# A change to a kernel

A Trainium2 kernel in raw Bass. Each change is traced through the code before it is run; then its result is given, and at the end why.

## The inputs

From the reference program:

~~~python
kernel_name = 'mk_adaln_d1_jaxref_r4_a8c630'
_drawn_inputs = setup_inputs
def setup_inputs(seed: int=0):
    np.random.seed(seed)
    _w = jnp.asarray
    def _L0_attn_setup():
        import jax, jax.numpy as jnp
        import numpy as np
        B, S, DIM = (2, 512, 256)
        H, DH = (16, 64)
        WIN = 128
        key = jax.random.key(seed)
        k1, k2, k3 = jax.random.split(key, 3)
        x = jax.random.normal(k1, (B, S, DIM), dtype=jnp.float32)
        Wqkv = jax.random.normal(k2, (DIM, 3 * H * DH), dtype=jnp.float32) * DIM ** (-0.5)
        Wout = jax.random.normal(k3, (H * DH, DIM), dtype=jnp.float32) * (H * DH) ** (-0.5)
        return {'x': x, 'Wqkv': Wqkv, 'Wout': Wout}
    _L0_attn_in = _L0_attn_setup()
    def _L0_ffn_setup():
        import math
        import jax, jax.numpy as jnp
        import numpy as np
        B, L, D, FF, E, K = (4, 512, 256, 1024, 8, 2)
        CAPACITY_FACTOR = 1.25
        T = B * L
        CAP = math.ceil(CAPACITY_FACTOR * T * K / E)
        key = jax.random.key(seed)
        ks = jax.random.split(key, 7)
        return {'h': jax.random.normal(ks[0], (B, L, D), dtype=jnp.float32), 'gate_w': 0.02 * jax.random.normal(ks[1], (E, D), dtype=jnp.float32), 'gate_b': jnp.zeros((E,), dtype=jnp.float32), 'W1': 0.02 * jax.random.normal(ks[2], (E, D, FF), dtype=jnp.float32), 'b1': jnp.zeros((E, FF), dtype=jnp.float32), 'W2': 0.02 * jax.random.normal(ks[3], (E, FF, D), dtype=jnp.float32), 'b2': jnp.zeros((E, D), dtype=jnp.float32)}
    _L0_ffn_in = _L0_ffn_setup()
    _L0_c = _w((lambda *s: np.random.randn(*s).astype(np.float32) * 0.05)(2, 256))
    _L0_wmod = _w((lambda *s: np.random.randn(*s).astype(np.float32) * 0.05)(256, 6 * 256) * 256 ** (-0.5))
    _d = {'L0_attn_x': _L0_attn_in['x'], 'L0_attn_Wqkv': _L0_attn_in['Wqkv'], 'L0_attn_Wout': _L0_attn_in['Wout'], 'L0_ffn_gate_w': _L0_ffn_in['gate_w'], 'L0_ffn_gate_b': _L0_ffn_in['gate_b'], 'L0_ffn_W1': _L0_ffn_in['W1'], 'L0_ffn_b1': _L0_ffn_in['b1'], 'L0_ffn_W2': _L0_ffn_in['W2'], 'L0_ffn_b2': _L0_ffn_in['b2'], 'L0_c': _L0_c, 'L0_wmod': _L0_wmod}
    _x0 = _d['L0_attn_x']
    _d['L0_attn_x'] = jax.random.normal(jax.random.fold_in(jax.random.key(seed), 1), (2, 2048, 256), dtype=_x0.dtype)
    del _x0
    return _d
def setup_inputs(seed=0):
    import zlib
    import numpy as np
    out = dict(_drawn_inputs(seed))
    spreads = {'L0_ffn_gate_b': (0.0, 0.8), 'L0_ffn_b1': (0.0, 0.8), 'L0_ffn_b2': (0.0, 0.8)}
    factors = {'L0_ffn_gate_w': 5.811, 'L0_ffn_W1': 7.522, 'L0_ffn_W2': 6.024}
    for name, (base, spread) in spreads.items():
        noise = np.random.default_rng([zlib.crc32(name.encode()), seed]).standard_normal(out[name].shape)
        drawn = base * np.exp(spread * noise) if base else spread * noise
        out[name] = jnp.asarray(drawn.astype(out[name].dtype))
    for name, factor in factors.items():
        out[name] = (out[name] * factor).astype(out[name].dtype)
    return out
~~~

## The kernel

This version passes the check below. Parts that the changes do not touch are left out, as marked.

~~~python
from contextlib import ExitStack
import concourse.bass as bass
from concourse import mybir
ALU = mybir.AluOpType
ACT = mybir.ActivationFunctionType
AX = mybir.AxisListType
F32 = mybir.dt.float32
F16 = mybir.dt.float16
BF16 = mybir.dt.bfloat16
I32 = mybir.dt.int32
U32 = mybir.dt.uint32
W_SCALE = 64.0
SPLIT_PRODUCTS = ((0, 0), (0, 1), (1, 0))
MASKED = -3.0e38
P = 128
D = 256
KD = D // P
H, DH = 16, 64
PAIRS = H // 2
INNER = H * DH
CHUNK = 512
TILES = CHUNK // P
FF, E, K = 1024, 8, 2
# ... lines 24 to 30 left out
def build(nc, x_in, wqkv_in, wout_in, gate_w, gate_b, w1_in, b1_in, w2_in, b2_in, c_in, wmod_in, out):
    B, S, _ = x_in.shape
    T = B * S
    NT = T // P
    NC = T // CHUNK
    CPB = S // CHUNK
# ... lines 37 to 49 left out
    with whole:
# ... lines 51 to 69 left out
        def stand_ge(eng, *waits):
            ready = [(s, v if isinstance(v, int) else eng.compute_val(v)) for s, v in waits]
            if not all(isinstance(v, int) for _, v in ready):
# ... lines 73 to 75 left out
        def load_expert(sp, dst, e):
            sp.dma_start(dst[:, 0, :].rearrange("p (k n) -> p k n", k=KD),
                         w1v[bass.ds(e, 1)].rearrange("e p k n -> (e p) k n")).then_inc(w_loaded, 16)
            sp.dma_start(dst[:, 1, :].rearrange("p (f n) -> p f n", f=FT),
                         w2v[bass.ds(e, 1)].rearrange("e p f n -> (e p) f n")).then_inc(w_loaded, 16)
        def at_least(eng, s, value):
            if not isinstance(value, int) or value > 0:
                eng.wait_ge(s, value)
        attn_stack = ExitStack()
        with attn_stack:
            sb = alloc(attn_stack)
            ps = lambda name, shape, dt: attn_stack.enter_context(nc.psum_tensor(name, shape, dt))
# ... lines 88 to 93 left out
            attn = sb("attn", [P, PAIRS, 2, CHUNK], F16)
            prob = sb("prob", [P, 2, TILES, P], F32)
            prob16 = sb("prob16", [P, 2, 2, TILES, P], F16)
            probT = sb("probT", [P, 2, 2 * TILES, P], F16)
            probT_cur = sb("probT_cur", [P, 2, 2 * TILES, P], F16)
            probT_prev = sb("probT_prev", [P, 2, 2 * TILES, P], F16)
            xn = sb("xn", [P, TILES, D], F32)
            h32 = sb("h32", [P, KD, CHUNK], F32)
            h2 = sb("h2", [P, TILES, D], F32)
            packed = sb("packed", [P, TILES, ROW], F16)
            token_no = sb("token_no", [P, NT], F32)
            h2T = sb("h2T", [P, 2, KD, CHUNK], F16)
            gated = sb("gated", [P, 2, D], F32)
            empty_row = sb("empty_row", [P, ROW], F16)
            zero_row = sb("zero_row", [P, 2, D], F32)
            identf = sb("identf", [P, P], F32)
            onesf = sb("onesf", [P, P], F32)
            ones16 = sb("ones16", [P, P], F16)
# ... lines 112 to 119 stand in the diff
            modcol = sb("modcol", [P, 4, B], F32)
            gwT = sb("gwT", [P, KD, E], F32)
            gate16 = sb("gate16", [P, KD, 2, E], F16)
            gbB = sb("gbB", [P, E], F32)
            expert_no = sb("expert_no", [P, E], F32)
            choice_base = sb("choice_base", [P, TILES, K], F32)
            half_neg = sb("half_neg", [P, TILES], F32)
            rowmax = sb("rowmax", [P, 2, TILES], F32)
            negmax = sb("negmax", [P, 2, TILES], F32)
            rowsum = sb("rowsum", [P, 2, TILES], F32)
            rinv = sb("rinv", [P, 2, TILES], F32)
            stats = [sb(f"stats{i}", [P, TILES, 6], F32) for i in range(2)]
            meanvar = [sb(f"meanvar{i}", [P, TILES, 2], F32) for i in range(2)]
            rstd = [sb(f"rstd{i}", [P, 2, TILES], F32) for i in range(2)]
            logit = sb("logit", [P, TILES, E], F32)
            lmax = sb("lmax", [P, TILES], F32)
            lsum = sb("lsum", [P, 2, TILES], F32)
            top = sb("top", [P, TILES, 8], F32)
# ... lines 138 to 147 left out
            score = [ps(f"score{i}", [P, TILES, 2 * P], F32) for i in range(2)]
            pt = ps("pt", [P, 2 * TILES, P], F16)
            pv = ps("pv", [P, CHUNK], F32)
# ... lines 151 to 157 left out
            def stage_dst(i, part):
                return wqkv[:, :, part, i * INNER:(i + 1) * INNER] if i < 3 else wout[:, :, part, :]
# ... lines 160 to 169 left out
            def norm_rows(dve, tile0, dst, mv, rs, rs_sem, xn_sem, n):
                dve.wait_ge(rs_sem, n)
                for s in range(TILES):
                    op = dve.tensor_scalar(dst[:, s, :], x[:, tile0 + s, :], mv[:, s, 0:1], rs[:, 1, s:s + 1],
# ... lines 174 to 180 left out
            with nc.Block() as block:
                @block.sync
                def _(sp):
                    for b in range(B):
                        sp.dma_start(cT[:, :, b], c_in[b].rearrange("(k p) -> p k", p=P), allow_slow_non_contiguous=True)\
                          .then_inc(small_loaded, 16)
                    sp.dma_start(wmod, wmod_in.rearrange("(k p) n -> p k n", p=P)).then_inc(small_loaded, 16)
                    for kd in range(KD):
                        sp.dma_start(gwT[:, kd, :], gate_w[:, kd * P:(kd + 1) * P].rearrange("e p -> p e"),
                                     allow_slow_non_contiguous=True).then_inc(small_loaded, 16)
                    sp.dma_start(gbB[:], gate_b.partition_broadcast(P)).then_inc(small_loaded, 16)
                    xt = x_rows.rearrange("(t p) d -> p t d", p=P)
                    sp.dma_start(x[:, 0:TILES, :], xt[:, 0:TILES, :]).then_inc(x0_loaded, 16)
                    for i in range(4):
                        sp.dma_start(stage_view[i], stage_src[i]).then_inc(stage_loaded[i], 16)
                    sp.dma_start(x[:, TILES:, :], xt[:, TILES:, :]).then_inc(x_loaded, 16)
                    sp.dma_start(b1T[:].rearrange("p e f -> p (e f)"), b1_in.rearrange("e (f p) -> p (e f)", p=P),
                                 allow_slow_non_contiguous=True).then_inc(b1_loaded, 16)
                @block.gpsimd
                def _(pool):
                    pool.memset(onesf[:], 1.0)
                    pool.memset(identf[:], 0.0)
                    pool.memset(keys_cur[:], 1.0).then_inc(consts, 1)
                    pool.wait_ge(consts, 1)
                    pool.affine_select(out=identf[:], in_=identf[:], pattern=[[-1, P]], compare_op=ALU.not_equal,
                                       fill=1.0, base=0, channel_multiplier=1)
                    pool.affine_select(out=above[:], in_=onesf[:], pattern=[[1, P]], compare_op=ALU.is_gt,
                                       fill=0.0, base=0, channel_multiplier=-1)
                    pool.affine_select(out=keys_cur[:], in_=keys_cur[:], pattern=[[1, P]], compare_op=ALU.is_ge,
                                       fill=0.0, base=0, channel_multiplier=-1)
                    pool.iota(token_no[:], pattern=[[P, NT]], base=0, channel_multiplier=1, allow_small_or_imprecise_dtypes=True)
                    pool.iota(expert_no[:], pattern=[[1, E]], base=0, channel_multiplier=0,
                              allow_small_or_imprecise_dtypes=True).then_inc(consts, 1)
                    reciprocal_std(pool, meanvar[0], rstd[0], ln_mv, ln_var, ln_rstd, 1)
                    for i in range(2, 4):
                        pool.wait_ge(split_hi, i + 1)
                        pool.tensor_tensor(stage_dst(i, 1), stage_view[i], stage_dst(i, 0), ALU.subtract).then_inc(split_lo, 1)
# ... lines 218 to 229 stand in the diff
                    dve.memset(half_neg[:], -0.5)
                    dve.wait_ge(consts, 2)
                    dve.tensor_copy(ident16[:], identf[:])
                    dve.tensor_copy(ones16[:], onesf[:])
                    dve.tensor_copy(above16[:], above[:])
                    dve.wait_ge(exp_c, 1)
                    dve.tensor_scalar(silT[:, 1, :], silT[:, 0, :], 1.0, None, ALU.add).then_inc(sil, 1)
                    dve.wait_ge(sil, 1)
                    dve.reciprocal(silT[:, 2, :], silT[:, 1, :]).then_inc(sil, 1)
                    dve.wait_ge(sil, 2)
                    dve.tensor_tensor(silT[:, 0, :], silT[:, 2, :], cT[:].rearrange("p k b -> p (k b)"), ALU.mult).then_inc(sil, 1)
                    dve.wait_ge(sil, 3)
                    dve.tensor_copy(silB[:], silT[:, 0, :].unsqueeze(2).to_broadcast([P, KD * B, P])).then_inc(sil_b, 1)
                    dve.tensor_scalar(gate16[:, :, 0, :], gwT[:], W_SCALE, None, ALU.mult).then_inc(sil, 1)
                    dve.wait_ge(sil, 4)
                    dve.scalar_tensor_tensor(gate16[:, :, 1, :], gwT[:], W_SCALE, gate16[:, :, 0, :], ALU.mult, ALU.subtract)
                    dve.wait_ge(x0_loaded, 16)
                    norm_stats(dve, 0, stats[0], meanvar[0], ln_stat, ln_mv, 1)
# ... lines 248 to 256 left out
                    for b in range(B):
                        dve.wait_ge(mod_mm, 2 + b)
                        ga, gb = score[b][:, 0:1, :], score[b][:, 3:4, :]
                        dve.tensor_copy(modrow[:, b, 1:2, :], score[b][:, 1:2, :])
                        dve.tensor_scalar(modrow[:, b, 2:3, :], score[b][:, 2:3, :], 1.0, None, ALU.add)
# ... lines 262 to 281 left out
                def _(pe):
# ... lines 283 to 285 left out
                    for j in range(4):
                        for kd in range(KD):
                            mm = pe.matmul(gen[0][:, j * B:(j + 1) * B], wmod[:, kd, j * P:(j + 1) * P], silm[:, kd, :],
                                           start=(kd == 0), stop=(kd == KD - 1))
                    mm.then_inc(mod_mm, 1)
                    pe.wait_ge(sil_b, 1)
                    for b in range(B):
                        flat = score[b][:].rearrange("p a b -> p (a b)")
                        for half in range(2):
                            for kd in range(KD):
                                mm = pe.matmul(flat[:, half * 512:(half + 1) * 512], silB[:, kd * B + b, :],
                                               wmod[:, kd, 2 * D + half * 512:2 * D + (half + 1) * 512],
                                               start=(kd == 0), stop=(kd == KD - 1))
                        mm.then_inc(mod_mm, 1)
# ... lines 300 to 303 left out
            STEPS = range(LAG, H + LAG)
            v_half = lambda half: [("v", half, s) for s in range(TILES)]
# ... lines 306 to 324 left out
            def group(c, name):
                kind = 0 if isinstance(c, int) and c == -1 else 1 if isinstance(c, int) and c == 0 else \
                    4 if isinstance(c, int) and c == NC else 3 if isinstance(c, int) and c == NC - 1 else 2
# ... lines 328 to 333 left out
                if kind >= 3:
                    before = before + counts[1] + (NC - 2) * counts[2]
# ... lines 336 to 340 left out
            (scores_done, merged, maxed, neg_ready, exp_done, rinv_ready, norm_ready, hi_ready, lo_ready, pt_done,
             probT_ready, cur_ready, prev_ready, pv_done, attn_hi, attn_lo, proj_hi, k_halo, v_halo) = (sem(n) for n in (
                 "scores_done", "merged", "maxed", "neg_ready", "exp_done", "rinv_ready", "norm_ready", "hi_ready",
                 "lo_ready", "pt_done", "probT_ready", "cur_ready", "prev_ready", "pv_done", "attn_hi", "attn_lo",
# ... lines 345 to 350 left out
            def proj_no(c, name):
                order = HEAD_QK + HEAD_V if isinstance(c, int) and c == 0 else [n for n in chunk_groups(False, False) if n[0] in "qkv"]
                return c * PROJ + order.index(name) + 1
            def batch(c):
                return c // CPB
            def rows_seen(eng, c):
                if isinstance(c, int) and c == NC:
                    eng.wait_ge(sent, 16 * TILES * K * (NC - 1))
                else:
                    eng.wait_ge(prev_ready, H * c + 2)
# ... lines 361 to 369 left out
            with nc.Block() as block:
                @block.sync
                def _(sp):
                    with sp.Fori(0, SLOTS // P) as i:
                        sp.dma_start(xbuf[bass.ts(i, P), :], empty_row[:]).then_inc(zero_sent, 16)
                    sp.wait_ge(zero_sent, 16 * (SLOTS // P))
                    with sp.Fori(0, T // (2 * P)) as i:
# ... lines 377 to 380 left out
                    sp.wait_ge(x2_ready, 2 * (NC - 1))
                    load_expert(sp, w32, 0)
                @block.tensor
                def _(pe):
                    def claim(c, name):
                        bank, before = group(c, name)
                        at_least(pe, gen_free[bank], before)
                        return gen[bank], gen_full[bank]
                    def ln_transposes(c, cn, label):
                        pe.wait_ge(ln_xn, cn + 1)
                        for kd in range(KD):
                            dst, full = claim(c, (label, kd))
                            for s in range(TILES):
                                mm = pe.transpose(dst[:, s * P:(s + 1) * P], xn[:, s, kd * P:(kd + 1) * P], identf[:])
                            mm.then_inc(full, 1)
                    def project_qk(c, name):
# ... lines 397 to 400 left out
                            pe.wait_ge(ln_lo, cn + 1)
                        dst, full = claim(c, name)
                        n = 0
                        for a, b in SPLIT_PRODUCTS:
                            for kd in range(KD):
                                mm = pe.matmul(dst[:], wqkv[:, kd, a, col:col + P], hT[:, cn % 2, kd, b, :],
                                               start=(n == 0), stop=(n == 5))
                                n += 1
                        mm.then_inc(full, 1)
                    def project_v(c, half, tiles=range(TILES)):
                        cn = c + 1
                        for s in tiles:
                            dst, full = claim(c, ("v", half, s))
                            n = 0
                            for a, b in SPLIT_PRODUCTS:
                                for kd in range(KD):
                                    mm = pe.matmul(dst[:], hT[:, cn % 2, kd, a, s * P:(s + 1) * P],
                                                   wqkv[:, kd, b, 2 * INNER + half * 512:2 * INNER + (half + 1) * 512],
# ... lines 419 to 445 stand in the diff
                        pe.wait_ge(lo_ready, u + 1)
                        at_least(pe, probT_ready, u)
                        for part in range(2):
# ... lines 449 to 463 stand in the diff
                            elif half == 0:
# ... lines 465 to 476 stand in the diff
                        pe.wait_ge(attn_lo, PAIRS * (c + 1))
                        for p in range(2):
                            dst, full = claim(c, ("out", p))
                            for s in range(2):
                                t = 2 * p + s
                                n = 0
                                for j in range(PAIRS):
                                    for a, b in SPLIT_PRODUCTS:
                                        mm = pe.matmul(dst[:, s * D:(s + 1) * D], attn[:, j, a, t * P:(t + 1) * P],
                                                       wout[:, j, b, :], start=(n == 0), stop=(n == 3 * PAIRS - 1))
                                        n += 1
                            mm.then_inc(full, 1)
                    def route_transposes(c):
                        pe.wait_ge(r_pack, c)
                        for part in range(2):
                            dst, full = claim(c, ("h2T", part))
                            half = dst[:].bitcast(F16)
                            for kd in range(KD):
                                for s in range(TILES):
                                    at = part * D + kd * P
                                    mm = pe.transpose(half[:, kd * CHUNK + s * P:kd * CHUNK + (s + 1) * P], packed[:, s, at:at + P], ident16[:])
                            mm.then_inc(full, 1)
                    def route_logits(c):
# ... lines 500 to 502 left out
                        dst, full = claim(c, ("logits",))
                        for s in range(TILES):
                            n = 0
                            for kd in range(KD):
                                for a, b in SPLIT_PRODUCTS:
                                    mm = pe.matmul(dst[:, s * E:(s + 1) * E], h2T[:, a, kd, s * P:(s + 1) * P], gate16[:, kd, b, :],
                                                   start=(n == 0), stop=(n == 3 * KD - 1))
                                    n += 1
                        mm.then_inc(full, 1)
                    def route_counts(c):
                        pe.wait_ge(r_soft, 11 * c)
                        dst, full = claim(c, ("counts",))
                        KE = K * E
                        hot = onehot[:].rearrange("p s c e -> p s (c e)")
                        for s in range(TILES + 1):
                            last = min(s, TILES - 1)
                            for m in range(last + 1):
                                mm = pe.matmul(dst[:, s * KE:(s + 1) * KE], above16[:] if m == s else ones16[:], hot[:, m, :],
                                               start=(m == 0), stop=(m == last))
                        mm.then_inc(full, 1)
                    def chunk(c, first, last):
                        for i in STEPS:
                            if i < H or not last:
                                scores(c, i)
                            weighted_values(c, i - 4)
                            if i - 2 < H or not last:
# ... lines 529 to 534 left out
                                route_counts(c)
                            if i == 5 and not last:
                                ln_transposes(c, c + 2, "lnT")
                            for name in [] if last else projections_at(i):
                                if name[0] == "v":
                                    project_v(c, 0, [name[2]])
                                else:
                                    project_qk(c, name)
                        if not last:
                            project_v(c, 1)
                        project_out(c)
                    ln_transposes(-1, 0, "ln0")
                    for j in range(PAIRS):
                        project_qk(-1, ("q", j))
                        project_qk(-1, ("k", j))
                    ln_transposes(-1, 1, "lnT")
                    for i in range(LAG):
                        scores(0, i)
                        if i >= 2:
# ... lines 554 to 560 stand in the diff
                    route_logits(NC)
                    route_counts(NC)
                @block.scalar
                def _(act):
                    def ln_modulate(c, cn, label):
                        for kd in range(KD):
                            bank, before = group(c, (label, kd))
                            stand_ge(act, (gen_full[bank], before + 1))
                            at_least(act, ln_lo, cn)
                            b = batch(clip(cn))
                            act.activation(h32[:, kd, :], gen[bank][:], ACT.Identity,
                                           bias=modcol[:, kd, bass.ds(b, 1)], scale=modcol[:, 2 + kd, bass.ds(b, 1)])\
                               .then_inc(gen_free[bank], 1)
                    def high(c, name):
                        cn = c + 1
                        bank, before = group(c, name)
                        act.wait_ge(gen_full[bank], before + 1)
                        if name[0] == "q":
                            at_least(act, scores_done, H * c + 2 * name[1] + 2)
                            dst = q[:, name[1], 0, :]
                        elif name[0] == "k":
                            act.wait_ge(k_halo, PAIRS * cn + name[1] + 1)
                            dst = k[:, name[1], 0, P:]
                        else:
                            act.wait_ge(v_halo, 2 * cn + name[1] + 1)
                            dst = v[:, 1 + name[2], 0, name[1] * 512:(name[1] + 1) * 512]
                        act.activation(dst, gen[bank][:], ACT.Copy, scale=1 / W_SCALE).then_inc(proj_hi, 1)
                    def exponentials(c, h):
                        u = H * c + h
                        act.wait_ge(neg_ready, u + 1)
                        at_least(act, lo_ready, u - 1)
                        for b in range(TILES):
                            mm = act.activation(prob[:, h % 2, b, :], score[h % 2][:, b, P:], ACT.Exp, scale=DH ** -0.5,
                                                bias=negmax[:, h % 2, b:b + 1], accum_out=rowsum[:, h % 2, b:b + 1])
                        mm.then_inc(exp_done, 1)
                    def prob_high(c, h):
                        u = H * c + h
                        act.wait_ge(norm_ready, u + 1)
                        at_least(act, pt_done, u - 1)
                        act.activation(prob16[:, h % 2, 0], prob[:, h % 2], ACT.Copy).then_inc(hi_ready, 1)
                    def copy_probT(c, h):
                        u = H * c + h
                        act.wait_ge(pt_done, u + 1)
                        at_least(act, prev_ready, u - 1)
                        at_least(act, cur_ready, u - 1)
                        act.activation(probT[:, h % 2], pt[:], ACT.Copy).then_inc(probT_ready, 1)
                    def attn_high(c, j):
                        act.wait_ge(pv_done, H * c + 2 * j + 2)
                        if j == 0:
                            at_least(act, x2_ready, 2 * c)
                        act.activation(attn[:, j, 0, :], pv[:], ACT.Copy).then_inc(attn_hi, 1)
# ... lines 612 to 624 left out
                    def chunk(c, first, last):
                        for i in STEPS:
                            if i <= H or not last:
# ... lines 628 to 638 left out
                            if i - 2 < H or not last:
                                copy_probT(c, i - 2)
                            if i <= H or not last:
                                prob_high(c, i - 1)
                            for name in [] if last else projections_at(i):
                                high(c, name)
                        if not last:
                            for s in range(TILES):
                                high(c, ("v", 1, s))
                    def clip(cn):
                        return cn % NC
                    ln_modulate(-1, 0, "ln0")
                    for name in HEAD_QK:
                        high(-1, name)
                    ln_modulate(-1, 1, "lnT")
                    for i in range(LAG):
                        if i >= 1:
                            exponentials(0, i - 1)
                        if i >= 2:
                            copy_probT(0, i - 2)
                        if i >= 1:
                            prob_high(0, i - 1)
# ... lines 661 to 667 stand in the diff
                    route_h2T(NC)
                    route_exp(NC)
                @block.vector
                def _(dve):
                    def clip(cn):
                        return cn % NC
                    def ln_first(cn):
                        norm_stats(dve, clip(cn) * TILES, stats[0], meanvar[0], ln_stat, ln_mv, cn + 1)
                    def ln_second(cn):
                        norm_rows(dve, clip(cn) * TILES, xn, meanvar[0], rstd[0], ln_rstd, ln_xn, cn + 1)
                    def ln_high(c, cn, label):
                        for kd in range(KD):
                            bank, before = group(c, (label, kd))
                            dve.wait_ge(gen_free[bank], before + 1)
                        dve.tensor_copy(hT[:, cn % 2, :, 0, :], h32[:]).then_inc(ln_hi, 1)
                    def low(c, name):
                        cn = c + 1
                        bank, _ = group(c, name)
# ... lines 686 to 694 left out
                    def keep_k(c, j):
                        dve.wait_ge(scores_done, H * c + 2 * j + 2)
                        dve.tensor_copy(k[:, j, :, 0:P], k[:, j, :, CHUNK:]).then_inc(k_halo, 1)
                    def keep_v(c, half):
                        dve.wait_ge(pv_done, H * c + (H // 2) * (half + 1))
                        cols = slice(half * 512, (half + 1) * 512)
                        dve.tensor_copy(v[:, 0, :, cols], v[:, TILES, :, cols]).then_inc(v_halo, 1)
                    def mask_own(c, h):
                        u = H * c + h
                        dve.wait_ge(probT_ready, u + 1)
                        at_least(dve, pv_done, u - 1)
                        dve.tensor_tensor(probT_cur[:, h % 2], probT[:, h % 2],
                                          keys_cur[:].unsqueeze(1).to_broadcast([P, 2 * TILES, P]), ALU.mult).then_inc(cur_ready, 1)
                    def merge(c, h):
                        sc = score[h % 2]
                        stand_ge(dve, (scores_done, H * c + h + 1))
                        dve.copy_predicated(sc[:, :, P:], above[:].bitcast(I32).unsqueeze(1).to_broadcast([P, TILES, P]), sc[:, :, 0:P])\
                           .then_inc(merged, 1)
                    def row_max(c, h):
                        dve.wait_ge(merged, H * c + h + 1)
                        dve.reduce_max(rowmax[:, h % 2, :], score[h % 2][:, :, P:], AX.X).then_inc(maxed, 1)
                    def negate_max(c, h):
                        dve.wait_ge(maxed, H * c + h + 1)
                        dve.tensor_scalar(negmax[:, h % 2, :], rowmax[:, h % 2, :], -(DH ** -0.5), None, ALU.mult).then_inc(neg_ready, 1)
                    def invert_sum(c, h):
                        dve.wait_ge(exp_done, H * c + h + 1)
                        dve.reciprocal(rinv[:, h % 2, :], rowsum[:, h % 2, :]).then_inc(rinv_ready, 1)
                    def normalise(c, h):
                        dve.wait_ge(rinv_ready, H * c + h + 1)
                        dve.tensor_tensor(prob[:, h % 2], prob[:, h % 2], rinv[:, h % 2, :].unsqueeze(2).to_broadcast([P, TILES, P]), ALU.mult)\
                           .then_inc(norm_ready, 1)
                    def softmax_step(c, i, last):
                        new, old = i < H or not last, i >= 1 and (i <= H or not last)
# ... lines 728 to 731 left out
                    def attn_low(c, j):
                        dve.wait_ge(attn_hi, PAIRS * c + j + 1)
                        dve.tensor_tensor(attn[:, j, 1, :], pv[:], attn[:, j, 0, :], ALU.subtract).then_inc(attn_lo, 1)
                    def add_attention(c, p):
                        bank, before = group(c, ("out", p))
                        at_least(dve, x2_ready, 2 * c + p)
# ... lines 738 to 759 left out
                    def route_top(c):
# ... lines 761 to 778 left out
                        for m in range(K):
                            dve.tensor_tensor(onehot[:, :, m, :], expert_no[:].unsqueeze(1).to_broadcast([P, TILES, E]),
                                              topf[:, :, m:m + 1].to_broadcast([P, TILES, E]), ALU.is_equal).then_inc(r_soft, 1)
                    def route_slots(c):
                        g = c - 1
                        n = 8 * (c - 1)
                        KE = K * E
# ... lines 786 to 806 left out
                    def chunk(c, first, last):
                        for i in STEPS:
# ... lines 809 to 821 left out
                            if i - 3 < H or not last:
# ... lines 823 to 844 left out
                    dve.memset(k[:, :, :, 0:P], 0.0).then_inc(k_halo, PAIRS)
                    dve.memset(v[:, 0, :, :], 0.0).then_inc(v_halo, 2)
                    ln_high(-1, 0, "ln0")
                    for n, name in enumerate(HEAD_QK):
                        low(-1, name)
                        if n == 3:
                            dve.wait_ge(x_loaded, 16)
                            ln_first(1)
                        if n == 5:
                            ln_second(1)
                    ln_high(-1, 1, "lnT")
                    ln_first(2)
                    for i in range(LAG):
                        softmax_step(0, i, False)
                        if i >= 3:
                            mask_own(0, i - 3)
                        for name in HEAD_V[2 * i:2 * i + 2]:
                            low(-1, name)
# ... lines 863 to 869 stand in the diff
                    norm_stats(dve, (NC - 1) * TILES, stats[1], meanvar[1], r_stat, r_mv, NC)
                    norm_rows(dve, (NC - 1) * TILES, h2, meanvar[1], rstd[1], r_rstd, r_xn, NC)
                    route_scale(dve, NC)
                    route_shift(dve, NC)
                    route_tokens(NC)
                    route_low(dve, NC)
                    route_softmax(NC)
                    route_top(NC)
                    route_slots(NC)
                @block.gpsimd
                def _(pool):
                    def ln_rstd_of(cn):
                        reciprocal_std(pool, meanvar[0], rstd[0], ln_mv, ln_var, ln_rstd, cn + 1)
                    def ln_low(cn):
                        pool.wait_ge(ln_hi, cn + 1)
                        pool.tensor_tensor(hT[:, cn % 2, :, 1, :], h32[:], hT[:, cn % 2, :, 0, :], ALU.subtract).then_inc(ln_lo, 1)
                    def prob_low(c, h):
                        pool.wait_ge(hi_ready, H * c + h + 1)
                        pool.tensor_tensor(prob16[:, h % 2, 1], prob[:, h % 2], prob16[:, h % 2, 0], ALU.subtract).then_inc(lo_ready, 1)
                    def mask_previous(c, h):
                        u = H * c + h
                        waits = [(probT_ready, u + 1)]
                        if not isinstance(c, int) or u >= 2:
                            waits.append((pv_done, u - 1))
                        stand_ge(pool, *waits)
                        pool.affine_select(out=probT_prev[:, h % 2], in_=probT[:, h % 2], pattern=[[0, 2 * TILES], [-1, P]],
                                           compare_op=ALU.is_gt, fill=zero, base=0, channel_multiplier=1).then_inc(prev_ready, 1)
# ... lines 897 to 905 left out
                    def chunk(c, first, last):
                        for i in STEPS:
                            if i - 3 < H or not last:
                                mask_previous(c, i - 3)
                            if i <= H or not last:
# ... lines 911 to 919 left out
                            if i == 11 and not last:
                                ln_low(c + 2)
                            if not first and 16 <= i < 16 + TILES:
                                scatter(c, [i - 16])
                        if first:
                            pool.wait_ge(zero_sent, 16 * (SLOTS // P))
                        if not last:
                            ln_rstd_of(c + 3)
                        if not first and not last:
                            pool.wait_ge(sent, 16 * TILES * K * c)
                    limit = pool.to_reg(SLOTS - 1)
                    zero = pool.to_reg(0.0)
                    ln_low(0)
                    ln_rstd_of(1)
                    ln_low(1)
                    ln_rstd_of(2)
                    for i in range(1, LAG):
                        if i >= 3:
# ... lines 938 to 944 stand in the diff
                    scatter(NC, range(TILES))
                    pool.wait_ge(sent, 16 * TILES * K * NC)
        ffn_stack = ExitStack()
        with ffn_stack:
            sb = alloc(ffn_stack)
            ps = lambda name, shape, dt: ffn_stack.enter_context(nc.psum_tensor(name, shape, dt))
            w1 = sb("w1", [P, 2, KD, 2, FF], F16)
            w2 = sb("w2", [P, 2, FT, 2, D], F16)
            rows = sb("rows", [P, 2, ST, ROW], F16)
            xT = sb("xT", [P, 2, 2 * KD, ST * P], F16)
            hid = sb("hid", [P, FT, 2, ST * P], F16)
            hid32 = sb("hid32", [P, 4, 512], F32)
            b2B = sb("b2B", [P, E, D], F32)
            y32 = sb("y32", [P, 2, 2, D], F32)
            up = [ps(f"up{i}", [P, 512], F32) for i in range(4)]
            down = [ps(f"down{i}", [P, 2, D], F32) for i in range(2)]
            tp = [ps(f"tp{i}", [P, 2 * KD, 2, P], F16) for i in range(2)]
            b2_loaded = sem("b2_loaded")
# ... lines 963 to 970 left out
            def split_views(par, i, part):
                if i < 2:
                    return w32[:, 0, i * FF:(i + 1) * FF], w1[:, par, i, part, :]
                f = (i - 2) * FT // 2
                return (w32[:, 1, (i - 2) * 1024:(i - 1) * 1024].rearrange("p (f n) -> p f n", n=D),
                        w2[:, par, f:f + FT // 2, part, :])
            with nc.Block() as block:
                @block.sync
                def _(sp):
                    def load_weights(e):
                        if not isinstance(e, int) or e > 0:
                            sp.wait_ge(w_lo, 4 * e)
                        load_expert(sp, w32, e)
                    def load_rows(e, par):
                        if not isinstance(e, int) or e > 0:
# ... lines 986 to 993 left out
                    with sp.Fori(0, E // 2 - 1) as i:
# ... lines 995 to 999 left out
                def _(pool):
# ... lines 1001 to 1014 left out
                    with pool.Fori(0, E // 2 - 1) as i:
# ... lines 1016 to 1022 left out
                def _(pe):
                    def transposes(e, par):
                        pe.wait_ge(rows_loaded[par], 8 * (e - par) + 16)
                        for g in range(DG):
                            n = (par * DG + g) % 2
                            pe.wait_ge(xT_ready, DG * e + g + 1)
                            for s in range(2):
                                for m in range(2 * KD):
                                    mm = pe.transpose(tp[n][:, m, s, :], rows[:, par, 2 * g + s, m * P:(m + 1) * P], ident16[:])
                            mm.then_inc(xT_full, 1)
                    def go_up(e, par, n):
# ... lines 1034 to 1037 left out
                        for ft in range(FT):
# ... lines 1039 to 1042 left out
                            for kd in range(KD):
                                for a, b in SPLIT_PRODUCTS:
                                    mm = pe.matmul(bank[:, 0:size], w1[:, par, kd, a, ft * P:(ft + 1) * P],
                                                   xT[:, par, b * KD + kd, lo:lo + size], start=(i == 0), stop=(i == 5))
                                    i += 1
                            mm.then_inc(up_full, 1)
                    def go_down(e, par, g):
                        n = (par * DG + g) % 2
                        part = min(g // 2, 2)
                        pe.wait_ge(hid_ready, 4 + UG * e + (part + 1) * FT)
                        pe.wait_ge(y_ready, DG * e + g + 1)
                        for s in range(2):
                            t = 2 * g + s
                            i = 0
                            for ft in range(FT):
                                for a, b in SPLIT_PRODUCTS:
                                    mm = pe.matmul(down[n][:, s, :], hid[:, ft, a, t * P:(t + 1) * P], w2[:, par, ft, b, :],
                                                   start=(i == 0), stop=(i == 3 * FT - 1))
                                    i += 1
                        mm.then_inc(down_full, 1)
# ... lines 1063 to 1077 left out
                    with pe.Fori(0, E // 2 - 1) as i:
# ... lines 1079 to 1083 left out
                def _(act):
                    act.wait_ge(b1_loaded, 16)
                    def split_high(e, par, i):
                        if i == 0:
                            act.wait_ge(w_loaded, 32 * (e + 1))
                            if not isinstance(e, int) or e > 1:
                                act.wait_ge(down_full, DG * e)
                        src, dst = split_views(par, i, 0)
                        act.activation(dst, src, ACT.Copy, scale=W_SCALE).then_inc(w_hi, 1)
# ... lines 1093 to 1105 left out
                    with act.Fori(0, E // 2 - 1) as i:
# ... lines 1107 to 1111 left out
                def _(dve):
# ... lines 1113 to 1117 left out
                    def copy_xT(e, par):
                        for g in range(DG):
                            n = (par * DG + g) % 2
                            dve.wait_ge(xT_full, DG * (e + 1) + g + 1)
                            if g == 0 and (not isinstance(e, int) or e > 0):
# ... lines 1123 to 1165 left out
                    with dve.Fori(0, E // 2 - 1) as i:
# ... lines 1167 to 1235 left out
~~~

## The check

Each version is built for the chip and then run in the instruction-level simulator with its race detector on. The run must end, and the outputs must be finite and agree with the reference within bounds. A version can fail by a data race, a semaphore race, a deadlock, NaN or inf, wrong values, a read of memory that it has not written, or a refusal by the build. The simulator fills memory that was never written with NaN and refuses most reads of bytes that still belong to an earlier tile. The race detector takes semaphore waits and drains, with what follows from them, as order. Queue order serves between TensorE's matmuls and transposes, except in the row-tile case below; on another engine it does not order a compute instruction's write after an earlier compute instruction's read, whatever the distance. It also counts as data races, when nothing orders them, two engines on one PSUM bank and 32-partition quadrant, reads included; two matmuls from different row tiles of one tiling mode into one bank and quadrant; and two Pool instructions in which different Q7 cores both read or both write the same 16 partitions, the cores being counted from each operand's start partition. A wait on an engine's compute instruction covers its earlier compute instructions. Most reads of SBUF or PSUM bytes last written under another tensor's name are refused, padding included.

## Change 1, to the kernel above

~~~diff
--- before.py
+++ after.py
@@ -112,8 +112,8 @@
             above16 = sb("above16", [P, P], F16)
             above = sb("above", [P, P], F32)
             keys_cur = sb("keys_cur", [P, P], F16)
-            ones_row = sb("ones_row", [1, P], BF16)
-            no_prev = sb("no_prev", [1, NC, P], BF16)
+            first_row = sb("first_row", [P, P], BF16)
+            no_prev = sb("no_prev", [P, P], BF16)
             cT = sb("cT", [P, KD, B], F32)
             silT = sb("silT", [P, 3, KD * B], F32)
             silB = sb("silB", [P, KD * B, P], F32)
@@ -218,12 +218,13 @@
                 @block.vector
                 def _(dve):
                     dve.memset(zero_row[:], 0.0)
+                    dve.memset(first_row[:], 0.0)
                     dve.memset(empty_row[:], 0.0).then_inc(rows_made, 1)
                     dve.wait_ge(rows_made, 1)
                     dve.memset(empty_row[:, 2 * D:].bitcast(I32), int(FAR))
-                    dve.memset(ones_row[:], 1.0)
-                    for c in range(NC):
-                        dve.memset(no_prev[:, c, :], MASKED if c % CPB == 0 else 0.0)
+                    for r in (0, DH):
+                        dve.memset(first_row[r:r + 1, :], 1.0)
+                    dve.memset(no_prev[:], MASKED)
                     dve.memset(carry[:], 0.0)
                     for c in range(K):
                         dve.memset(choice_base[:, :, c:c + 1], float(c * CAP))
@@ -419,27 +420,33 @@
                                                    start=(n == 0), stop=(n == 5))
                                     n += 1
                             mm.then_inc(full, 1)
-                    def scores(c, h):
-                        if h >= H:
-                            c, h = c + 1, h - H
-                        u, j, r = H * c + h, h // 2, DH * (h % 2)
-                        dst = score[h % 2]
-                        if h % 2 == 0:
-                            if isinstance(c, int) and c == 0:
+                    def scores(c, u):
+                        if u >= H:
+                            c, u = c + 1, u - H
+                        n_unit, j, part = H * c + u, u // 2, u % 2
+                        dst = score[part]
+                        if part == 0:
+                            if c == 0:
                                 for name in qk_pair(j):
                                     bank, before = group(-1, name)
                                     pe.wait_ge(gen_free[bank], before + 1)
                             else:
-                                pe.wait_ge(norm_ready, H * (c - 1) + h + 6)
-                        at_least(pe, exp_done, u - 1)
-                        for b in range(TILES):
+                                pe.wait_ge(norm_ready, H * (c - 1) + u + 6)
+                        at_least(pe, exp_done, n_unit - 1)
+                        for i in range(2):
+                            b = 2 * part + i
+                            alone = b == 0 and c % CPB == 0
                             for n, (a, m) in enumerate(SPLIT_PRODUCTS):
-                                mm = pe.matmul(dst[:, b, :], q[r:r + DH, j, a, b * P:(b + 1) * P],
-                                               k[r:r + DH, j, m, b * P:(b + 2) * P], start=(n == 0),
-                                               stop=(n == 2), skip_group_check=(b == 0))
-                            if b == 0:
-                                mm = pe.matmul(dst[:, 0, 0:P], ones_row[:], no_prev[:, c, :], start=False, stop=True,
-                                               skip_group_check=True)
+                                for hd in range(2):
+                                    r = DH * hd
+                                    mm = pe.matmul(dst[:, 2 * hd + i, :], q[r:r + DH, j, a, b * P:(b + 1) * P],
+                                                   k[r:r + DH, j, m, b * P:(b + 2) * P], start=(n == 0),
+                                                   stop=(n == 2), skip_group_check=alone)
+                            if alone:
+                                for hd in range(2):
+                                    r = DH * hd
+                                    mm = pe.matmul(dst[:, 2 * hd, 0:P], first_row[r:r + DH, :], no_prev[r:r + DH, :],
+                                                   start=False, stop=True, skip_group_check=True)
                         mm.then_inc(scores_done, 1)
                     def transposes(c, h):
                         u = H * c + h
@@ -449,15 +456,15 @@
                             for b in range(TILES):
                                 mm = pe.transpose(pt[:, part * TILES + b, :], prob16[:, h % 2, part, b, :], ident16[:])
                         mm.then_inc(pt_done, 1)
-                    def weighted_values(c, h):
-                        u, j, r = H * c + h, h // 2, DH * (h % 2)
-                        pe.wait_ge(prev_ready, u + 1)
-                        pe.wait_ge(cur_ready, u + 1)
-                        if h % 2 == 0:
+                    def weighted_values(c, u):
+                        n_unit, j, part = H * c + u, u // 2, u % 2
+                        pe.wait_ge(prev_ready, n_unit + 1)
+                        pe.wait_ge(cur_ready, n_unit + 1)
+                        if part == 0:
                             at_least(pe, attn_lo, PAIRS * c + j)
-                        if h % (H // 2) == 0:
-                            half = h // (H // 2)
-                            if isinstance(c, int) and c == 0:
+                        if u % (H // 2) == 0:
+                            half = u // (H // 2)
+                            if c == 0:
                                 for s in range(TILES):
                                     bank, before = group(-1, ("v", half, s))
                                     pe.wait_ge(gen_free[bank], before + 1)
@@ -465,12 +472,15 @@
                                 pe.wait_ge(attn_lo, PAIRS * c)
                             else:
                                 pe.wait_ge(x2_ready, 2 * c)
-                        for b in range(TILES):
+                        for i in range(2):
+                            b = 2 * part + i
                             n = 0
                             for a, m in SPLIT_PRODUCTS:
                                 for blk, pr in ((b + 1, probT_cur), (b, probT_prev)):
-                                    mm = pe.matmul(pv[r:r + DH, b * P:(b + 1) * P], v[:, blk, a, h * DH:(h + 1) * DH],
-                                                   pr[:, h % 2, m * TILES + b, :], start=(n == 0), stop=(n == 5))
+                                    for hd in range(2):
+                                        r, h = DH * hd, 2 * j + hd
+                                        mm = pe.matmul(pv[r:r + DH, b * P:(b + 1) * P], v[:, blk, a, h * DH:(h + 1) * DH],
+                                                       pr[:, part, m * TILES + 2 * hd + i, :], start=(n == 0), stop=(n == 5))
                                     n += 1
                         mm.then_inc(pv_done, 1)
                     def project_out(c):
@@ -554,7 +564,7 @@
                             transposes(0, i - 2)
                         project_v(-1, i // 2, range(2 * (i % 2), 2 * (i % 2) + 2))
                     chunk(0, True, False)
-                    with pe.Fori(1, NC - 1) as c:
+                    for c in range(1, NC - 1):
                         chunk(c, False, False)
                     chunk(NC - 1, False, True)
                     route_transposes(NC)
@@ -661,7 +671,7 @@
                         for name in HEAD_V[2 * i:2 * i + 2]:
                             high(-1, name)
                     chunk(0, True, False)
-                    with act.Fori(1, NC - 1) as c:
+                    for c in range(1, NC - 1):
                         chunk(c, False, False)
                     chunk(NC - 1, False, True)
                     route_pack(NC)
@@ -863,7 +873,7 @@
                         if i == 1:
                             ln_second(2)
                     chunk(0, True, False)
-                    with dve.Fori(1, NC - 1) as c:
+                    for c in range(1, NC - 1):
                         chunk(c, False, False)
                     chunk(NC - 1, False, True)
                     dve.wait_ge(x2_ready, 2 * NC)
@@ -938,7 +948,7 @@
                             mask_previous(0, i - 3)
                         prob_low(0, i - 1)
                     chunk(0, True, False)
-                    with pool.Fori(1, NC - 1) as c:
+                    for c in range(1, NC - 1):
                         chunk(c, False, False)
                     chunk(NC - 1, False, True)
                     reciprocal_std(pool, meanvar[1], rstd[1], r_mv, r_var, r_rstd, NC)
~~~

### Trace

1. The diff, in order.
 - SBUF: `ones_row` [1,P] becomes `first_row` [P,P], and `no_prev` shrinks from [1,NC,P] to [P,P], both BF16.
 - VectorE prelude: zero memset of `first_row`, 1.0 in rows 0 and 64, and `no_prev` all MASKED.
 - `scores`: a unit becomes two query tiles of both heads of a pair. It touches the `score` banks, `exp_done`, `norm_ready` and `scores_done`.
 - `weighted_values`: the same regrouping. It touches `pv`, `attn_lo` and `pv_done`.
 - Four `Fori(1, NC - 1)` loops become Python loops.

2. Space. Before, the two tensors took 256 + 8·256 = 2304 bytes per partition (T = 4096, NC = 8). After, they take 256 + 256 = 512. The footprint falls.

3. Are both values of `first_row` ordered? The zero memset precedes `dve.memset(empty_row[:], 0.0).then_inc(rows_made, 1)`, and `dve.wait_ge(rows_made, 1)` stands before the 1.0 memsets. A wait on the later instruction covers the earlier one, so the write-after-write is ordered. Rows 0 and 64 are disjoint, and partition 64 is a quadrant start. The PE reads come in the next Block, where the old `ones_row` and `no_prev` reads also stood. Both tensors are written over all 128 partitions, so no read finds unwritten bytes.

4. Does the mask product have the right value? The contraction runs over 64 rows, r to r+63. Row r gives 1·MASKED and the other 63 give 0·MASKED. MASKED = -3.0e38 is finite in bf16, so each zero product is a zero rather than NaN. The sum is one MASKED, as in the old K=1 product. For other chunks the old code added 0.0, and omitting that changes nothing.

5. Which chunks get the mask? CPB = 2048/512 = 4, so `alone` holds for b = 0 at c = 0 and c = 4. `scores` rewrites `c, u = c + 1, u - H` before `alone` is computed, so chunk(3) at i = 16 yields c = 4, u = 0, part 0, and masks. Chunk(0) at i = 16 yields c = 1 and does not. Every even unit, for each of the 8 pairs, has b = 0 at i = 0. Part 1 has b = 2, 3 and never masks.

6. Row tiles. Heads 0 and 1 use partitions 0–63 and 64–127, which are two row tiles of one mode and now interleave. Can they meet in a bank? `score[part]` is [P,4,256] F32, 4 KiB, two banks: slots 0 and 1 in the first, 2 and 3 in the second. The destination is `dst[:, 2 * hd + i, :]`: hd 0 takes slots 0 and 1, hd 1 takes slots 2 and 3. The mask uses slots 0 and 2 with the same r. Unit u+2 repeats the mapping, so each bank only ever sees one of these row tiles. The printed PSUM tensors before and around it are whole banks (4 KiB, 4 KiB, 2 KiB, 2 KiB), so the slots do not straddle. The prelude products into `score` contract over all 128 rows and belong to another tiling mode.

7. Written bits. The Trainium skill's PSUM page says that a first matmul clears the bits of the whole bank on the quadrants it writes. In bank A for part 0 the order is slot 0 n=0 (clear), n=1, n=2, mask with start=False onto set bits, then slot 1 n=0. The mask precedes the second clear. Slot 0 is complete by then, and only bits are cleared. Bank B does the same with slots 2 and 3. The interleaved open groups lie in different banks. `skip_group_check=alone` covers the product that stops before its mask; elsewhere stop at n = 2 ends the group.

8. Do the consumers match the new slot meaning? `merge`, `row_max`, the exponentials and `normalise` treat each of the four slots alike. `mask_own` and `mask_previous` broadcast over all eight slots. `transposes` stores at `part * TILES + b`, where b is the slot. The reader takes `m * TILES + 2 * hd + i`: for hd=1, i=1, m=1 that is 7, the low part of slot 3. That slot was scored for tile 2·part+1 of the second head, and it is written to pv[64:128] at that tile's columns. It matches.

9. The `pv` bank. Each product contracts over 128 partitions and writes 64 output partitions, 0–63 or 64–127: different column tiles and quadrants. For hd=0 and hd=1 at n = 0 each clears only its own two quadrants, so neither disturbs the other. `n += 1` stands outside the hd loop, so both start at 0 and stop at 5. Tile b+1 begins only after tile b's six products.

10. Is `pv` free when written? Unit 0 of a pair now writes columns 0–255 of both halves, unit 1 writes 256–511. Unit 0 waits `attn_lo >= PAIRS * c + j`; for c=2, j=3 that is 19, all previous pairs read. `attn_high` waits `pv_done` at H·c+2j+2, after both units, and `attn_low` follows `attn_hi`. ACT, VectorE and PE never share the bank unordered.

11. q, k and v lifetimes. `keep_k` and `high` for q wait `scores_done` at H·c+2j+2, after both units of pair j, and both heads are finished there too. For V, units 0–7 cover j = 0–3, heads 0–7, columns 0–511, half 0; units 8–15 cover heads 8–15. `u % (H // 2) == 0` waits at 0 and 8, and `keep_v` at 8 and 16 matches. The q/k readiness wait at part 0 also serves part 1 through queue order.

12. Score reuse and counts. Unit n waits `exp_done >= n-1`, so unit n-2 of the same buffer is exhausted. Each unit still makes one `scores_done` and one `pv_done` increment, 16 per chunk. For n=2 the wait is 1; for n=127 it is 126. The probability buffers keep parity u % 2, as ACT and Pool use.

13. Unrolled loops. c runs 1 to 6 on all four engines. `group` gives kind 2 to an integer outside -1, 0, 7 and 8, which is what a register got. `c == 0` is a Python comparison now that every caller passes an int. For c=1 the else branch waits `norm_ready >= 0+u+6`, as before. `proj_no` special-cases only c == 0; in the printed projection code cn = c+1 is at least 2 here. `rows_seen` special-cases only NC. `mask_previous` has u at least 16, so it keeps its `pv_done` wait. `stand_ge` accepts ints, as in the head calls. Its tail and several routing bodies are left out, so nothing is inferred from them.

14. Weighing. No printed line breaks the order, the bits or the indices. The riskiest new access is the interleaved pair of row tiles into `score`, and `dst[:, 2 * hd + i, :]` closes it by giving each its own bank. The residue is the two open groups in `pv`, which lie in disjoint quadrants, and the unseen routing lines under integer c. The forecast is a pass.

Verdict before the run: it passes the check (chance of passing: 87 in 100).

### Result

The version passed the check. It also gave the right result on a Trainium2 chip.

## Why change 1 passed

A near version failed with a data race:

~~~text
RaceCondition: Serialization hazard (Pool instruction with Q7 core 4 reading SBUF partitions 64-79 then Pool instruction with Q7 core 0 reading SBUF partitions 64-79): the earlier instruction is Pool instruction #12 and engine Pool is only synchronized with Pool instructions through #8 when the current instruction issues; two Q7 cores both reading, or both writing, the same 16 SBUF partitions at the same time can corrupt data and hang the Pool engine (seen on trn2 hardware). Make the Pool engine wait for the earlier instruction's completion before it issues the current one.
Earlier instruction:
[cut]
~~~

From that version to this one:

~~~diff
--- before.py
+++ after.py
@@ -201,5 +201,4 @@
                     pool.memset(onesf[:], 1.0)
                     pool.memset(identf[:], 0.0)
-                    pool.memset(first_row[:], 1.0)
                     pool.memset(keys_cur[:], 1.0).then_inc(consts, 1)
                     pool.wait_ge(consts, 1)
@@ -210,7 +209,4 @@
                     pool.affine_select(out=keys_cur[:], in_=keys_cur[:], pattern=[[1, P]], compare_op=ALU.is_ge,
                                        fill=0.0, base=0, channel_multiplier=-1)
-                    for r in (0, DH):
-                        pool.affine_select(out=first_row[r:r + DH, :], in_=first_row[r:r + DH, :], pattern=[[0, P]],
-                                           compare_op=ALU.is_equal, fill=0.0, base=0, channel_multiplier=1)
                     pool.iota(token_no[:], pattern=[[P, NT]], base=0, channel_multiplier=1, allow_small_or_imprecise_dtypes=True)
                     pool.iota(expert_no[:], pattern=[[1, E]], base=0, channel_multiplier=0,
@@ -223,7 +219,10 @@
                 def _(dve):
                     dve.memset(zero_row[:], 0.0)
+                    dve.memset(first_row[:], 0.0)
                     dve.memset(empty_row[:], 0.0).then_inc(rows_made, 1)
                     dve.wait_ge(rows_made, 1)
                     dve.memset(empty_row[:, 2 * D:].bitcast(I32), int(FAR))
+                    for r in (0, DH):
+                        dve.memset(first_row[r:r + 1, :], 1.0)
                     dve.memset(no_prev[:], MASKED)
                     dve.memset(carry[:], 0.0)
~~~

The change needs `first_row` to be one at partitions 0 and 64 and zero elsewhere, so that each head's 64-row product adds exactly one `MASKED`.

The near version built it on Pool, with `pool.affine_select` over `first_row[r:r + DH, :]` for `r` in `(0, DH)`. At `r` = 64 the cores are counted from the operand's start, so core 0 reads partitions 64-79. A full-height Pool instruction starting at 0 reads those with core 4. The message names exactly these cores and partitions, with no Pool wait between. The later instruction is the `r` = 64 select, the only shown one starting there. The earlier is likely a neighbouring full-height select such as that of `keys_cur`. The `r` = 0 slice uses only cores 0-3 and cannot be it. The rule comes from the message and the check.

This version writes the row on VectorE, where no such core map applies. `dve.memset(first_row[:], 0.0)` stands before the increment of `rows_made`, and `dve.wait_ge(rows_made, 1)` precedes `dve.memset(first_row[r:r + 1, :], 1.0)`, which closes write-after-write.

The other risk, two row tiles in one bank, is closed by `dst[:, 2 * hd + i, :]`: head 0 keeps slots 0 and 1, head 1 slots 2 and 3, one 2 KiB bank each.

The trace in hindsight. The forecast was right. Step 3 decided the `first_row` writes through `rows_made`, and step 6 the row tiles through slots 0-1 and 2-3. The trace did not note that building the row on Pool at partition 64 would race. The result settles two open doubts of step 14: the check accepts the two interleaved groups in `pv`, and the left-out routing lines work with an integer `c`. Step 6 assumed bank alignment partly from printed neighbours; step 13 set aside the hidden tail of `stand_ge`.

To carry over. When a change builds a constant in a partition slice that does not start at 0, check which engine writes it: on Pool, recount the cores from the slice's start against unwaited full-height neighbours. When it interleaves two row tiles, check that each keeps its own PSUM bank.
